# A change to a kernel

A Trainium2 kernel in raw Bass. Each change is traced through the code before it is run; then its result is given, and at the end why.

## The inputs

From the reference program:

~~~python
kernel_name = 'mk_decoder_postln_d1_seqx_r4_c4b664'
~~~

The reference program's inputs, by name, type and shape:

~~~text
x: float32 [4, 512, 512]
ctx_512: float32 [4, 512, 128]
L0_attn_time_decay: float32 [512]
L0_attn_time_first: float32 [512]
L0_attn_time_mix_key: float32 [1, 1, 512]
L0_attn_time_mix_value: float32 [1, 1, 512]
L0_attn_time_mix_receptance: float32 [1, 1, 512]
L0_attn_Wk: float32 [512, 512]
L0_attn_Wv: float32 [512, 512]
L0_attn_Wr: float32 [512, 512]
L0_attn_Wo: float32 [512, 512]
L0_xattn_Wq: float32 [128, 128]
L0_xattn_Wk: float32 [128, 128]
L0_xattn_gamma_raw: float32 []
L0_ffn_wq: float32 [512, 2048]
L0_ffn_bq: float32 [2048]
L0_ffn_wk: float32 [512, 2048]
L0_ffn_bk: float32 [2048]
L0_ffn_wv: float32 [512, 2048]
L0_ffn_bv: float32 [2048]
L0_ffn_wo: float32 [2048, 512]
L0_ffn_bo: float32 [512]
L0_ffn_ln1_w: float32 [512]
L0_ffn_ln1_b: float32 [512]
L0_ffn_ln2_w: float32 [512]
L0_ffn_ln2_b: float32 [512]
L0_ffn_w_gate: float32 [512, 4]
L0_ffn_we1: float32 [4, 512, 512]
L0_ffn_be1: float32 [4, 512]
L0_ffn_we2: float32 [4, 512, 512]
L0_ffn_be2: float32 [4, 512]
~~~

## The kernel

This version passes the check below. Parts that the changes do not touch are left out, as marked.

~~~python
from contextlib import ExitStack
import numpy as np
# ... lines 3 to 8 stand in the diff
P = 128
B, T, D = 4, 512, 512
C = D // P
TC = T // P
HEADS = 16
GH = 4
NG = HEADS // GH
E = 4
# ... lines 17 to 20 left out
RPG = ROUNDS // NG
KTH = (TOPK - 1) % 8
assert ROUNDS == RPG * NG
EPS = 1e-5
# ... lines 25 to 30 stand in the diff
                  ("ln1w", 4), ("ln1b", 4), ("ln2w", 4), ("ln2b", 4), ("be1", 16), ("gamma", 1)]:
    COL[_name] = _n
    _n += _w
NCOL = _n
def block_a(nc, dram, x1_d, sim_d):
    with ExitStack() as ctx:
        def sb(name, shape):
            return ctx.enter_context(nc.sbuf_tensor(name, shape, F32))
        def sem(name):
            return ctx.enter_context(nc.semaphore(name))
        W = sb("W", [P, 4, C, D])
# ... lines 42 to 45 left out
        xT = sb("xT", [P, C, T + 1])
        xr = sb("xr", [P, TC, D])
# ... lines 48 to 50 left out
        qk = sb("qkA", [P, 2, T])
# ... lines 52 to 69 left out
        z = sb("z", [P, TC, D])
        st = sb("stA", [P, TC, 6])
# ... lines 72 to 75 left out
        x1 = sb("x1A", [P, TC, D])
        ps = ctx.enter_context(nc.psum_tensor("psA", [P, 8, 512], F32))
        E1, E2S, E2, E1S = 0, 1, 2, 3
        Y = 6
# ... lines 80 to 97 left out
        s_y = sem("a_y")
# ... lines 99 to 106 left out
        def _(sp):
            sp.dma_start(xT[:, :, :], dram["xT"][0]).then_inc(s_xT, 16)
            sp.dma_start(vec[:, :], dram["vec"]).then_inc(s_const, 16)
            sp.dma_start(wqk[:, :, :], dram["wqkT"]).then_inc(s_const, 16)
            for i in range(4):
                sp.dma_start(W[:, i, :, :], dram["W"][i]).then_inc(s_const, 16)
            sp.sem_inc(s_x1o, 16)
            sp.sem_inc(s_simo, 16)
            with sp.Fori(0, B) as b:
                sp.wait_ge(s_mix, 12 * b + 18)
                sp.dma_start(xT[:, :, :], dram["xT"][(b + 1) % B]).then_inc(s_xT, 16)
                sp.wait_ge(s_sev, 6 * b + 6)
                sp.dma_start(sim_d[b], sim[:, :, :]).then_inc(s_simo, 16)
                sp.wait_ge(s_x1, b + 1)
                sp.dma_start(x1_d[b], x1[:, :, :]).then_inc(s_x1o, 16)
            sp.wait_ge(s_simo, 16 * B + 16)
            sp.wait_ge(s_x1o, 16 * B + 16)
            sp.wait_ge(s_xT, 16 * B + 16)
        @block.gpsimd
        def _(pool):
            nc.gpsimd.memset(mhalf[:, :], -0.5).then_inc(s_half, 1)
            pool.wait_ge(s_half, 1)
            pool.dma_start(cT[:, :], dram["cT"][0]).then_inc(s_cT, 16)
            pool.dma_start(xr[:, :, :], dram["x"][0]).then_inc(s_xr, 16)
            def ev_products(b, c):
# ... lines 132 to 134 left out
                nc.gpsimd.tensor_tensor(ev[:, i, :], ee[:, i, E2S, :], vs[:, i, :], ALU.mult).then_inc(s_ev, 1)
                nc.gpsimd.tensor_tensor(p2[:, i, :], ee[:, i, E2, :], vs[:, i, :], ALU.mult).then_inc(s_ev, 1)
            def sum_products(b, c):
                i = c % 2
                pool.wait_ge(s_scan, 4 * b + c + 1)
                nc.gpsimd.tensor_tensor(q1[:, i, :], ee[:, i, E1, :], Dn[:, i, 0:T], ALU.mult).then_inc(s_pq, 1)
                nc.gpsimd.tensor_tensor(p1[:, i, :], ee[:, i, E1, :], Nm[:, i, 0:T], ALU.mult).then_inc(s_pq, 1)
            with pool.Fori(0, B) as b:
# ... lines 143 to 148 left out
                pool.dma_start(cT[:, :], dram["cT"][(b + 1) % B]).then_inc(s_cT, 16)
# ... lines 150 to 152 left out
                pool.dma_start(xr[:, :, :], dram["x"][(b + 1) % B]).then_inc(s_xr, 16)
            pool.wait_ge(s_cT, 16 * B + 16)
            pool.wait_ge(s_xr, 16 * B + 16)
        @block.scalar
        def _(act):
# ... lines 158 to 160 left out
            act.sem_inc(s_vt, 2)
            def shift_parts(bm, c):
                act.wait_ge(s_mix, 12 * bm + 3 * c + 6)
                for m in range(3):
                    nc.scalar.mul(tmp[:, c % 2, m, :], xT[:, c, 0:T], omm[:, 4 * m + c:4 * m + c + 1]).then_inc(s_sh, 1)
            def chunk(b, c):
# ... lines 167 to 172 left out
                act.drain()
# ... lines 174 to 176 left out
                act.drain()
# ... lines 178 to 183 left out
            with act.Fori(0, B) as b:
# ... lines 185 to 187 left out
                for j in range(2):
                    act.wait_ge(s_sps, 6 * b + j + 1)
                    nc.scalar.copy(qk[:, j, :], ps[:, Y + j, :]).then_inc(s_sev, 1)
# ... lines 191 to 199 left out
        def _(dve):
# ... lines 201 to 205 left out
            v.tensor_scalar(omm[:, :], vec[:, 0:12], -1.0, 1.0, ALU.mult, ALU.add).then_inc(s_pre, 1)
            dve.wait_ge(s_pre, 5)
            v.tensor_scalar(td[:, :], td[:, :], -1.0, None, ALU.mult)
            dve.sem_inc(s_mix, 6)
            dve.sem_inc(s_dg, 2)
            dve.sem_inc(s_rw, 4)
            dve.sem_inc(s_z, 4)
            def mixes(bm):
                for c in range(C):
                    for m in range(3):
                        dve.wait_ge(s_sh, 12 * bm + 3 * c + m + 1)
                        v.scalar_tensor_tensor(mk[:, m, c, :], xT[:, c, 1:T + 1],
                                               vec[:, COL["mix"] + 4 * m + c:COL["mix"] + 4 * m + c + 1],
                                               tmp[:, c % 2, m, :], ALU.mult, ALU.add).then_inc(s_mix, 1)
            def exponents(b, c):
                k = ps[:, 3 * (c % 2), :]
                v.drain()
                dve.wait_ge(s_proj, 12 * b + 3 * c + 1)
                v.tensor_tensor_scan(Mx[:, 1:T + 1], td[:, c:c + 1].to_broadcast([P, T]), k, MX0, ALU.add, ALU.max)
                v.drain()
                v.scalar_tensor_tensor(dg[:, c % 2, 0, :], k, vec[:, COL["first"] + c:COL["first"] + c + 1],
                                       Mx[:, 0:T], ALU.add, ALU.subtract)
                v.scalar_tensor_tensor(dg[:, c % 2, 1, :], Mx[:, 0:T], td[:, c:c + 1], k, ALU.add,
                                       ALU.subtract).then_inc(s_dg, 1)
            def sums(b, c):
# ... lines 231 to 234 left out
                v.tensor_tensor_scan(Nm[:, i, 1:T + 1], ee[:, i, E1S, :], ev[:, i, :], 0.0, ALU.mult,
                                     ALU.add).then_inc(s_scan, 1)
            def outputs(b, c):
                i = c % 2
                v.drain()
# ... lines 240 to 242 left out
                v.drain()
                v.reciprocal(rec[:, :], den[:, :])
                v.scalar_tensor_tensor(num2[:, :], th[:, i, :], 1.0, num[:, :], ALU.add, ALU.mult)
                v.drain()
                v.scalar_tensor_tensor(rw[:, c, :], num2[:, :], 0.5, rec[:, :], ALU.mult,
                                       ALU.mult).then_inc(s_rw, 1)
            dve.wait_ge(s_xT, 16)
            mixes(0)
            with dve.Fori(0, B) as b:
# ... lines 252 to 263 left out
                v.drain()
                dve.wait_ge(s_xr, 16 * b + 16)
                for t in range(TC):
                    dve.wait_ge(s_y, 4 * b + t + 1)
                    v.tensor_tensor(z[:, t, :], ps[:, Y + t % 2, :], xr[:, t, :], ALU.add).then_inc(s_z, 1)
                    v.drain()
                    v.bn_stats(st[:, t, :], z[:, t, :])
                v.drain()
                for t in range(TC):
                    v.bn_aggr(mv[:, t, :], st[:, t, :])
                v.drain()
                v.tensor_scalar(var[:, :], mv[:, :, 1], EPS, None, ALU.add).then_inc(s_var, 1)
                dve.wait_ge(s_x1o, 16 * b + 16)
                dve.wait_ge(s_rstd, b + 1)
                for t in range(TC):
                    ins = v.tensor_scalar(x1[:, t, :], z[:, t, :], mv[:, t, 0:1], rstd[:, t:t + 1],
                                          ALU.subtract, ALU.mult)
                ins.then_inc(s_x1, 1)
        @block.tensor
        def _(pe):
            mm = nc.tensor.matmul
            pe.wait_ge(s_const, 96)
            def project(b, c):
# ... lines 287 to 290 left out
                for m in range(3):
                    for k in range(C):
                        ins = mm(ps[:, 3 * (c % 2) + m, :], W[:, m, k, c * P:(c + 1) * P], mk[:, m, k, :],
                                 start=(k == 0), stop=(k == C - 1))
                    ins.then_inc(s_proj, 1)
            with pe.Fori(0, B) as b:
# ... lines 297 to 299 left out
                for j in range(2):
                    pe.wait_ge(s_z, 4 * b + 3 + j)
                    mm(ps[:, Y + j, :], wqk[:, j, :], cT[:, :], start=True, stop=True).then_inc(s_sps, 1)
                pe.wait_ge(s_sev, 6 * b + 2)
                for t in range(TC):
                    if t >= 2:
                        pe.wait_ge(s_sev, 6 * b + t + 1)
                    mm(ps[:, Y + t % 2, :], qk[:, 0, t * P:(t + 1) * P], qk[:, 1, :], start=True,
# ... lines 308 to 312 left out
                for t in range(TC):
                    if t >= 2:
                        pe.wait_ge(s_z, 4 * b + t + 3)
                    for c in range(C):
                        ins = mm(ps[:, Y + t % 2, :], rw[:, c, t * P:(t + 1) * P], W[:, 3, c, :],
                                 start=(c == 0), stop=(c == C - 1))
# ... lines 319 to 326 stand in the diff
        ident = sb("ident", [P, P])
        rope = sb("rope", [P, 4, T])
        causal = sb("causal", [P, P])
        before = sb("before", [P, TC, E, E])
        bo = sb("bo", [P, D])
        wg = sb("wg", [P, C, E])
# ... lines 333 to 346 stand in the diff
        var = sb("var", [P, TC])
# ... lines 348 to 354 stand in the diff
        sx = Pr
        x1 = Vg
        nmax = sb("nmax", [P, TC])
        rsum = sb("rsum", [P, TC])
# ... lines 359 to 370 stand in the diff
        s_pre = sem("c_pre")
        s_half = sem("c_half")
        s_tkin = sem("c_tkin")
        s_tkdone = sem("c_tkdone")
# ... lines 375 to 377 left out
        s_xAT = sem("c_xAT")
        s_xATe = sem("c_xATe")
        s_var = sem("c_var")
        s_rstd = sem("c_rstd")
# ... lines 382 to 388 stand in the diff
        s_sh = sem("c_sh")
        s_rs = sem("c_rs")
        s_rope = sem("c_rope")
        s_S = sem("c_S")
        s_nm = sem("c_nm")
        s_P = sem("c_P")
        s_Pn = sem("c_Pn")
        s_T = sem("c_T")
        s_PT = sem("c_PT")
        s_PV = sem("c_PV")
# ... lines 399 to 405 stand in the diff
        s_comb = sem("c_comb")
        s_cT = sem("c_cT")
        s_cTe = sem("c_cTe")
        s_h1 = sem("c_h1")
        s_gel = sem("c_gel")
        s_y = sem("c_y")
        s_ye = sem("c_ye")
        s_fin = sem("c_fin")
        s_out = sem("c_out")
        block = ctx.enter_context(nc.Block())
        @block.sync
        def _(sp):
            sp.dma_start(tk[:, :, :], sim_d[0]).then_inc(s_tkin, 16)
            sp.dma_start(sx[:, :, :], sim_d[0]).then_inc(s_xin, 16)
            sp.dma_start(x1[:, :, :], x1_d[0]).then_inc(s_xin, 16)
            for dst, name in [(vec[:, :], "vec"), (ident[:, :], "ident"), (rope[:, :, :], "rope"),
# ... lines 422 to 472 stand in the diff
            act.wait_ge(s_const, 128)
# ... lines 474 to 484 stand in the diff
                bias = vec[:, bass.ds(COL["bq"] + 16 * a + n_head(hh), 1)]
                act.wait_ge(s_QK, 8 * G + 8 + 2 * hh + a + 1)
                act.wait_ge(s_rope, 2 * n + 1 + a)
                A(sh[0:64, a, :], ps[64:128, bank, :], ACT.Identity, bias=bias[64:128, :])
                A(sh[64:128, a, :], ps[0:64, bank, :], ACT.Identity, bias=bias[0:64, :]).then_inc(s_sh, 1)
            def exps(n):
                for t in range(TC):
                    act.wait_ge(s_nm, 4 * n + max(t, 1) + 1)
                    A(Pr[:, t, 0:(t + 1) * P], s_tile(t), ACT.Exp, bias=nmax[:, t:t + 1],
                      accum_out=rsum[:, t:t + 1]).then_inc(s_P, 1)
            def s_tile(t):
                return [ps[:, SA, 0:P], ps[:, SA, P:3 * P], ps[:, SB, 0:3 * P], ps[:, SC, 0:4 * P]][t]
            def pt_out(n):
                act.wait_ge(s_T, 3 * n + 1)
                nc.scalar.copy(PT[:, 0, :], ps[:, SA, :]).then_inc(s_PT, 1)
                act.wait_ge(s_T, 3 * n + 2)
                nc.scalar.copy(PT[:, 1, P:T], ps[:, SB, 0:3 * P])
                nc.scalar.copy(PT[:, 3, 3 * P:T], ps[:, SB, 3 * P:T]).then_inc(s_PT, 1)
# ... lines 503 to 520 stand in the diff
                with act.Fori(0, NG) as g:
                    G = b * NG + g
# ... lines 523 to 528 stand in the diff
                    for hh in range(GH):
                        n = 4 * G + hh
                        exps(n)
                        if hh == 0:
# ... lines 533 to 543 stand in the diff
                    A(lg[:, 2 + 2 * i, :, :], lg[:, 1 + 2 * i, :, :], ACT.Exp).then_inc(s_lgx, 1)
# ... lines 545 to 556 stand in the diff
            dve.wait_ge(s_const, 128)
            dve.wait_ge(s_pre, 1)
            v.tensor_scalar(gam[:, 0:1], gam[:, 2:3], 1.0, 0.125, ALU.add, ALU.mult)
            v.tensor_scalar(gam[:, 1:2], gam[:, 2:3], -0.5, 1.5, ALU.mult, ALU.add)
# ... lines 561 to 566 stand in the diff
                        v.max(m8[:, t, :], tk[:, t, :])
                    v.drain()
                    for t in tiles:
                        v.match_replace(tk[:, t, :], m8[:, t, :], tk[:, t, :], NEG)
                    v.drain()
            def layer_norm(k, src, dst):
                v.drain()
                for t in range(TC):
                    v.bn_stats(st[:, t, :], src[:, t, :])
                v.drain()
                for t in range(TC):
                    v.bn_aggr(mv[:, t, :], st[:, t, :])
                v.drain()
                v.tensor_scalar(var[:, :], mv[:, :, 1], EPS, None, ALU.add).then_inc(s_var, 1)
                dve.wait_ge(s_rstd, k)
                for t in range(TC):
                    ins = v.tensor_scalar(dst[:, t, :], src[:, t, :], mv[:, t, 0:1], rstd[:, t:t + 1],
                                          ALU.subtract, ALU.mult)
                return ins
            def s_tile(t):
                return [ps[:, SA, 0:P], ps[:, SA, P:3 * P], ps[:, SB, 0:3 * P], ps[:, SC, 0:4 * P]][t]
            def rotate(G, g, hh, a):
                n = 4 * G + hh
                bank = PJ + 2 * (hh % 2) + a
                dve.wait_ge(s_sh, 2 * n + a + 1)
                v.scalar_tensor_tensor(rc[:, a, :], ps[:, bank, :], vec[:, bass.ds(COL["bq"] + 16 * a + 4 * g + hh, 1)],
# ... lines 593 to 599 stand in the diff
                        dve.wait_ge(s_S, 4 * n + 2)
                    for t in (t0, t0 + 1):
                        if t0 == 2:
                            dve.wait_ge(s_S, 4 * n + t + 1)
                        diag = s_tile(t)[:, t * P:(t + 1) * P]
                        v.tensor_tensor(diag, diag, causal[:, :], ALU.add)
                    v.drain()
                    for t in (t0, t0 + 1):
                        v.tensor_reduce(nmax[:, t:t + 1], s_tile(t), AX.X, ALU.max, negate=True).then_inc(s_nm, 1)
            def normalise(n):
                for t0 in (0, 2):
                    dve.wait_ge(s_P, 4 * n + t0 + 2)
                    v.reciprocal(rinv[:, t0:t0 + 2], rsum[:, t0:t0 + 2])
                    v.drain()
                    for t in (t0, t0 + 1):
                        ins = v.tensor_scalar(Pr[:, t, 0:(t + 1) * P], Pr[:, t, 0:(t + 1) * P], rinv[:, t:t + 1],
                                              None, ALU.mult)
                ins.then_inc(s_Pn, 1)
            def threshold(k):
                v.drain()
                v.tensor_copy(thr[:, :], m8[:, :, KTH]).then_inc(s_tkdone, 1)
            def adjacency(k):
                for t in range(TC):
                    dve.wait_ge(s_xth, 4 * k + t + 1)
                    v.tensor_scalar(tx[:, t, :], tx[:, t, :], 1.0, None, ALU.add)
                v.drain()
                for t in range(TC):
                    v.scalar_tensor_tensor(sx[:, t, :], sx[:, t, :], thr[:, t:t + 1], tx[:, t, :], ALU.is_ge,
                                           ALU.mult).then_inc(s_xA, 1)
                v.drain()
            def symmetric(k):
                for t in range(TC):
                    dve.wait_ge(s_xAT, 4 * k + t + 1)
                    v.tensor_tensor(tx[:, t, :], ps[:, PJ + t, :], sx[:, t, :], ALU.add).then_inc(s_xATe, 1)
                v.drain()
                for t in range(TC):
                    v.tensor_scalar(tx[:, t, :], tx[:, t, :], gam[:, 0:1], None, ALU.mult)
                v.drain()
                for t in range(TC):
                    v.scalar_tensor_tensor(x2[:, t, :], x1[:, t, :], gam[:, 1:2], tx[:, t, :], ALU.mult, ALU.add)
            dve.wait_ge(s_tkin, 16)
            take_largest(range(TC), ROUNDS)
            threshold(0)
            adjacency(0)
# ... lines 644 to 649 stand in the diff
                with dve.Fori(0, NG) as g:
                    G = b * NG + g
                    dve.wait_ge(s_tkin, 16 * b + 32)
# ... lines 653 to 655 left out
                    for hh in range(GH):
# ... lines 657 to 662 left out
                            rotate(G, g, hh + 1, 1)
                        take_largest([hh], RPG - 2)
                    for t in range(TC):
# ... lines 666 to 671 stand in the diff
                def over(x):
                    return x.rearrange("p (t o) -> p t o", o=1).to_broadcast([P, TC, E])
                dve.wait_ge(s_lg, b + 1)
                v.tensor_copy(lg[:, 0, :, :], ps[:, SA, 0:TC * E].rearrange("p (t e) -> p t e", e=E))
                v.drain()
                v.tensor_reduce(r1[:, 0, :], lg[:, 0, :, :], AX.X, ALU.max)
                v.drain()
                v.tensor_tensor(lg[:, 1, :, :], lg[:, 0, :, :], over(r1[:, 0, :]), ALU.subtract).then_inc(s_lge, 1)
                dve.wait_ge(s_lgx, 2 * b + 1)
                v.tensor_reduce(r1[:, 1, :], lg[:, 2, :, :], AX.X, ALU.add)
                v.drain()
                v.reciprocal(r1[:, 2, :], r1[:, 1, :])
                v.drain()
                v.tensor_tensor(lg[:, 0, :, :], lg[:, 2, :, :], over(r1[:, 2, :]), ALU.mult)
                v.drain()
                v.tensor_reduce(r1[:, 3, :], lg[:, 0, :, :], AX.X, ALU.max)
                for j in range(E):
                    pj = lg[:, 0, :, j:j + 1].to_broadcast([P, TC, E])
                    v.tensor_tensor(cmp_[:, 0, :, :, j], pj, lg[:, 0, :, :], ALU.is_gt)
                    v.tensor_tensor(cmp_[:, 1, :, :, j], pj, lg[:, 0, :, :], ALU.is_equal)
                v.drain()
                v.tensor_tensor(cmp_[:, 2, :, :, :], cmp_[:, 1, :, :, :], before[:, :, :, :], ALU.mult)
                v.tensor_tensor(lg[:, 3, :, :], lg[:, 0, :, :], over(r1[:, 3, :]), ALU.subtract).then_inc(s_lge, 1)
                v.drain()
                v.tensor_tensor(cmp_[:, 1, :, :, :], cmp_[:, 0, :, :, :], cmp_[:, 2, :, :, :], ALU.add)
                v.drain()
                v.tensor_reduce(lg[:, 5, :, :], cmp_[:, 1, :, :, :], AX.X, ALU.add)
                v.drain()
                dve.wait_ge(s_lgx, 2 * b + 2)
                v.scalar_tensor_tensor(lg[:, 1, :, :], lg[:, 5, :, :], 2.0, lg[:, 4, :, :], ALU.is_lt, ALU.mult)
                v.drain()
                v.tensor_reduce(r1[:, 4, :], lg[:, 1, :, :], AX.X, ALU.add)
                v.drain()
                v.reciprocal(r1[:, 5, :], r1[:, 4, :])
                v.drain()
                v.tensor_tensor(lg[:, 5, :, :], lg[:, 1, :, :], over(r1[:, 5, :]), ALU.mult).then_inc(s_comb, 1)
                def add_expert(e):
                    for t in range(TC):
                        v.drain()
# ... lines 711 to 726 stand in the diff
                for t in range(TC):
                    v.tensor_tensor(h[:, t, :], x2[:, t, :], bo[:, :], ALU.add)
        @block.tensor
        def _(pe):
            mm = nc.tensor.matmul
            tr = nc.tensor.transpose
            pe.wait_ge(s_const, 128)
            pe.sem_inc(s_QK, 8)
            pe.sem_inc(s_V, 4)
# ... lines 736 to 748 stand in the diff
                        pe.wait_ge(s_Oe, 4 * G + 2 * hh + a + 1)
# ... lines 750 to 773 stand in the diff
                    ins = tr(ps[:, SA, t * P:(t + 1) * P], Pr[:, t, 0:P], ident[:, :])
                ins.then_inc(s_T, 1)
                for t in range(1, TC):
                    tr(ps[:, SB, (t - 1) * P:t * P], Pr[:, t, P:2 * P], ident[:, :])
                tr(ps[:, SB, 3 * P:T], Pr[:, 3, 3 * P:T], ident[:, :]).then_inc(s_T, 1)
                for t in range(2, TC):
                    ins = tr(ps[:, SC, (t - 2) * P:(t - 1) * P], Pr[:, t, 2 * P:3 * P], ident[:, :])
                ins.then_inc(s_T, 1)
            def weigh_values(G, n, hh):
                if hh == 0:
                    pe.wait_ge(s_Ve, 4 * G + 4)
                pe.wait_ge(s_OT, n + 1)
                for i, j in enumerate((0, 1, 3, 2)):
                    pe.wait_ge(s_PT, 3 * n + (1, 2, 2, 3)[i])
                    ins = mm(ps[:, PV, j * P:T], Vg[:, j, hh * P:(hh + 1) * P], PT[:, j, j * P:T], start=(i == 0),
                             stop=(i == 3), skip_group_check=True)
                ins.then_inc(s_PV, 1)
            def project_out(G, heads):
# ... lines 792 to 800 stand in the diff
                pe.wait_ge(s_xA, 4 * k + 4)
                for t in range(TC):
                    for m in range(TC):
                        ins = tr(ps[:, PJ + t, m * P:(m + 1) * P], sx[:, m, t * P:(t + 1) * P], ident[:, :])
                    ins.then_inc(s_xAT, 1)
            transposed_adjacency(0)
            transposed(0, 0)
# ... lines 808 to 857 stand in the diff
                    ins = tr(ps[0:E, SB, t * P:(t + 1) * P], lg[:, 5, t, :], ident[:, :])
                ins.then_inc(s_cT, 1)
                pe.wait_ge(s_cTe, b + 1)
                for t in range(TC):
                    mm(ps[:, SA + t, :], combT[:, t * P:(t + 1) * P], be2[:, :], start=True, stop=True).then_inc(s_y, 1)
                pe.wait_ge(s_gel, 16 * b + 8)
                transposed_adjacency(b + 1)
                expert_out(0)
                for e in range(1, E):
                    expert_in(e)
                    if e == E - 1:
                        pe.wait_ge(s_gel, 16 * b + 20)
                        transposed(b + 1, 0)
                    expert_out(e)
def decoder(nc, dram, out):
    x1_d = nc.dram_tensor("x1_scratch", (B, P, TC, D), F32, kind="Internal").ap()
    sim_d = nc.dram_tensor("sim_scratch", (B, P, TC, T), F32, kind="Internal").ap()
    block_a(nc, dram, x1_d, sim_d)
    block_c(nc, dram, x1_d, sim_d, out)
def rope_tables():
    f = np.float32
    inv = f(1.0) / np.power(f(10000.0), np.arange(0, P, 2, dtype=f) / f(P)).astype(f)
    ang = (np.arange(T, dtype=f)[:, None] * inv[None, :]).astype(f)
    ang = np.concatenate([ang, ang], 1).T
    cos, sin = np.cos(ang).astype(f), np.sin(ang).astype(f)
    sin[:P // 2] *= -1
    s = f(P ** -0.5)
    return np.ascontiguousarray(np.stack([cos * s, sin * s, cos, sin], 1))
def kernel(**inputs):
    from concourse import bacc
    from concourse.bass_utils import run_bass_kernel_spmd
    a = {k: np.asarray(v) for k, v in inputs.items()}
    def rows(w):
        return w.reshape(-1, P, w.shape[-1]).transpose(1, 0, 2)
    def feat(w):
        return w.reshape(-1, P).T
    def tokens(x):
        return x.reshape(B, TC, P, -1).transpose(0, 2, 1, 3)
    f = "L0_ffn_"
    r = "L0_attn_"
    vec = np.concatenate(
        [feat(a[r + "time_mix_" + n]) for n in ("key", "value", "receptance")]
        + [feat(a[r + "time_decay"]), feat(a[r + "time_first"])]
        + [feat(a[f + n]) for n in ("bq", "bk", "bv", "ln1_w", "ln1_b", "ln2_w", "ln2_b", "be1")]
# ... lines 902 to 907 stand in the diff
        "vec": vec,
        "wqkT": np.stack([a["L0_xattn_Wq"].T, a["L0_xattn_Wk"].T], 1),
        "W": np.stack([rows(a[r + n]) for n in ("Wk", "Wv", "Wr", "Wo")]),
        "x": tokens(a["x"]),
        "xT": np.pad(xT, ((0, 0), (0, 0), (0, 0), (1, 0))),
        "cT": a["ctx_512"].transpose(0, 2, 1),
        "ident": np.eye(P, dtype=np.float32),
        "rope": rope_tables(),
        "causal": np.where(q[None, :] > q[:, None], np.float32(NEG), np.float32(0)),
        "before": before,
# ... lines 918 to 929 stand in the diff
    dram = {k: nc.dram_tensor("in_" + k, w.shape, mybir.dt.from_np(w.dtype), kind="ExternalInput").ap()
            for k, w in arrays.items()}
    out = nc.dram_tensor("out_x", (B, P, TC, D), F32, kind="ExternalOutput").ap()
    decoder(nc, dram, out)
    res = run_bass_kernel_spmd(nc, [{"in_" + k: w for k, w in arrays.items()}], core_ids=[0])
    y = res.results[0]["out_x"]
    return y.transpose(0, 2, 1, 3).reshape(B, T, D)
~~~

## The check

Each version is built for the chip and then run in the instruction-level simulator with its race detector on. The run must end, and the outputs must be finite and agree with the reference within bounds. A version can fail by a data race, a semaphore race, a deadlock, NaN or inf, wrong values, a read of memory that it has not written, or a refusal by the build. The simulator fills memory that was never written with NaN and refuses most reads of bytes that still belong to an earlier tile. The race detector takes semaphore waits and drains, with what follows from them, as order. Queue order serves between TensorE's matmuls and transposes, except in the row-tile case below; on another engine it does not order a compute instruction's write after an earlier compute instruction's read, whatever the distance. It also counts as data races, when nothing orders them, two engines on one PSUM bank and 32-partition quadrant, reads included; two matmuls from different row tiles of one tiling mode into one bank and quadrant; and two Pool instructions in which different Q7 cores both read or both write the same 16 partitions, the cores being counted from each operand's start partition. A wait on an engine's compute instruction covers its earlier compute instructions. Most reads of SBUF or PSUM bytes last written under another tensor's name are refused, padding included.

## Change 1, to the kernel above

~~~diff
--- before.py
+++ after.py
@@ -3,6 +3,7 @@
 import concourse.bass as bass
 from concourse import mybir
 F32 = mybir.dt.float32
+F32R = mybir.dt.float32r
 ALU = mybir.AluOpType
 ACT = mybir.ActivationFunctionType
 AX = mybir.AxisListType
@@ -25,6 +26,9 @@
 SIM_SCALE = float(1.0 / (np.sqrt(np.float32(DM // XHEADS)) * XHEADS))
 NEG = -1e30
 MX0 = -1e38
+SETS = NG + E // 2
+MATS = 4 * SETS
+SLOTS = (2, 0, 1, 3)
 COL = {}
 _n = 0
 for _name, _w in [("mix", 12), ("decay", 4), ("first", 4), ("bq", 16), ("bk", 16), ("bv", 16),
@@ -319,8 +323,8 @@
                     ins.then_inc(s_y, 1)
 def block_c(nc, dram, x1_d, sim_d, out):
     with ExitStack() as ctx:
-        def sb(name, shape):
-            return ctx.enter_context(nc.sbuf_tensor(name, shape, F32))
+        def sb(name, shape, dt=F32):
+            return ctx.enter_context(nc.sbuf_tensor(name, shape, dt))
         def sem(name):
             return ctx.enter_context(nc.semaphore(name))
         vec = sb("vec", [P, NCOL])
@@ -333,14 +337,19 @@
         be2 = sb("be2", [E, D])
         gam = sb("gam", [P, 4])
         mhalf = sb("mhalf", [P, TC])
-        wa = sb("wa", [P, 4, C, GH * P])
-        we = sb("we", [P, 2, C, D])
+        ws = sb("ws", [P, 2, C * D])
+        wh = sb("wh", [P, 4, C, D], F32R)
+        wl = sb("wl", [P, 4, C, D], F32R)
+        wgh = sb("wgh", [P, C, E], F32R)
+        wgl = sb("wgl", [P, C, E], F32R)
         tk = sb("tk", [P, TC, T])
         m8 = sb("m8", [P, TC, 8])
         thr = sb("thr", [P, TC])
         x2 = sb("x2", [P, TC, D])
         xn = sb("xn", [P, TC, D])
-        xT = sb("xnT", [P, C, T])
+        xf = sb("xf", [P, 2, T])
+        xh = sb("xh", [P, C, T], F32R)
+        xl = sb("xl", [P, C, T], F32R)
         h = sb("h", [P, TC, D])
         st = sb("st", [P, TC, 6])
         mv = sb("mv", [P, TC, 2])
@@ -348,7 +357,6 @@
         rstd = sb("rstd", [P, TC])
         sh = sb("sh", [P, 2, T])
         rc = sb("rc", [P, 2, T])
-        rs_ = sb("rs_", [P, 2, T])
         qk = sb("qk", [P, 2, 2, T])
         Vg = sb("Vg", [P, TC, GH * P])
         Pr = sb("Pr", [P, TC, T])
@@ -359,12 +367,13 @@
         rinv = sb("rinv", [P, TC])
         PT = sb("PT", [P, TC, T])
         tx = PT
-        OT = sb("OT", [P, GH, T])
-        hm = sb("hm", [P, 2, C, T])
+        of = sb("of", [P, 2, T])
+        oh = sb("oh", [P, GH, T], F32R)
+        ol = sb("ol", [P, GH, T], F32R)
         lg = sb("lg", [P, 6, TC, E])
         r1 = sb("r1", [P, 6, TC])
         cmp_ = sb("cmp", [P, 3, TC, E, E])
-        combT = sb("combT", [E, T])
+        combT = rc[0:E, 0, :]
         ps = ctx.enter_context(nc.psum_tensor("ps", [P, 8, 512], F32))
         PJ, SA, SB, SC, PV = 0, 4, 5, 6, 7
         s_const = sem("c_const")
@@ -382,7 +391,13 @@
         s_xn = sem("c_xn")
         s_nT = sem("c_nT")
         s_nTe = sem("c_nTe")
-        s_w = [sem(f"c_w{i}") for i in range(4)]
+        s_ws = [sem(f"c_ws{i}") for i in range(2)]
+        s_wh = sem("c_wh")
+        s_split = sem("c_split")
+        s_xs = sem("c_xs")
+        s_Oh = sem("c_Oh")
+        s_Os = sem("c_Os")
+        s_hs = sem("c_hs")
         s_QK = sem("c_QK")
         s_V = sem("c_V")
         s_Ve = sem("c_Ve")
@@ -399,7 +414,6 @@
         s_OT = sem("c_OT")
         s_O = sem("c_O")
         s_Oe = sem("c_Oe")
-        s_we = [sem(f"c_we{i}") for i in range(2)]
         s_lg = sem("c_lg")
         s_lge = sem("c_lge")
         s_lgx = sem("c_lgx")
@@ -422,51 +436,82 @@
                               (causal[:, :], "causal"), (before[:, :, :, :], "before"), (bo[:, :], "bo"),
                               (wg[:, :, :], "wg"), (be2[:, :], "be2")]:
                 sp.dma_start(dst, dram[name]).then_inc(s_const, 16)
-            sp.sem_inc(s_out, 16)
+            def load(b, st, i):
+                sp.wait_ge(s_split, MATS * b + 4 * st + i + 1)
+                sp.dma_start(ws[:, i % 2, :], dram["wset"][st, i]).then_inc(s_ws[i % 2], 16)
+            sp.wait_ge(s_tkdone, 1)
+            sp.dma_start(tk[:, :, :], sim_d[1]).then_inc(s_tkin, 16)
             with sp.Fori(0, B) as b:
-                sp.wait_ge(s_tkdone, b + 1)
-                sp.dma_start(tk[:, :, :], sim_d[(b + 1) % B]).then_inc(s_tkin, 16)
                 with sp.Fori(0, NG) as g:
-                    G = b * NG + g
-                    sp.wait_ge(s_QK, 8 * G + 8)
-                    sp.dma_start(wa[:, 0, :, :], dram["wq"][g]).then_inc(s_w[0], 16)
-                    sp.dma_start(wa[:, 1, :, :], dram["wk"][g]).then_inc(s_w[1], 16)
-                    sp.wait_ge(s_O, 4 * G + 4)
-                    sp.dma_start(wa[:, 3, :, :], dram["wo"][g]).then_inc(s_w[3], 16)
+                    for i in range(4):
+                        load(b, g, i)
+                for i in range(4):
+                    load(b, NG, i)
                 sp.wait_ge(s_PV, 16 * b + 16)
                 sp.dma_start(sx[:, :, :], sim_d[(b + 1) % B]).then_inc(s_xin, 16)
                 sp.dma_start(x1[:, :, :], x1_d[(b + 1) % B]).then_inc(s_xin, 16)
-                for e in range(E):
-                    sp.wait_ge(s_h1, 16 * b + 4 * e + 4)
-                    sp.dma_start(we[:, 0, :, :], dram["we1"][e]).then_inc(s_we[0], 16)
-                    sp.wait_ge(s_y, 20 * b + 4 * e + (8 if e else 4))
-                    sp.dma_start(we[:, 1, :, :], dram["we2"][e]).then_inc(s_we[1], 16)
-                sp.wait_ge(s_fin, b + 1)
-                sp.dma_start(out[b], tx[:, :, :]).then_inc(s_out, 16)
-            sp.wait_ge(s_out, 16 * B + 16)
+                sp.wait_ge(s_tkdone, b + 2)
+                sp.dma_start(tk[:, :, :], sim_d[(b + 2) % B]).then_inc(s_tkin, 16)
+                for i in range(4):
+                    load(b, NG + 1, i)
+            sp.wait_ge(s_tkin, 16 * B + 32)
         @block.gpsimd
         def _(pool):
             nc.gpsimd.memset(mhalf[:, :], -0.5).then_inc(s_half, 1)
             pool.wait_ge(s_half, 1)
             pool.wait_ge(s_const, 128)
+            pool.sem_inc(s_split, 2)
+            pool.sem_inc(s_Os, 2)
             def root(n):
                 pool.wait_ge(s_var, n)
                 nc.gpsimd.tensor_tensor(rstd[:, :], var[:, :], mhalf[:, :], ALU.pow).then_inc(s_rstd, 1)
             def sines(n, a):
                 pool.wait_ge(s_sh, 2 * n + a + 1)
-                nc.gpsimd.tensor_tensor(rs_[:, a, :], sh[:, a, :], rope[:, 2 * a + 1, :], ALU.mult).then_inc(s_rs, 1)
+                nc.gpsimd.tensor_tensor(sh[:, a, :], sh[:, a, :], rope[:, 2 * a + 1, :], ALU.mult).then_inc(s_rs, 1)
+            def weight_lo(K, i):
+                pool.wait_ge(s_wh, K + 1)
+                nc.gpsimd.tensor_tensor(wl[:, SLOTS[i], :, :].rearrange("p c n -> p (c n)"), ws[:, i % 2, :],
+                                        wh[:, SLOTS[i], :, :].rearrange("p c n -> p (c n)"),
+                                        ALU.subtract).then_inc(s_split, 1)
+            def head_lo(n, hh):
+                pool.wait_ge(s_Oh, n + 1)
+                nc.gpsimd.tensor_tensor(ol[:, hh, :], of[:, hh % 2, :], oh[:, hh, :], ALU.subtract).then_inc(s_Os, 1)
+            for i in range(4):
+                weight_lo(i, i)
             root(1)
             root(2)
             with pool.Fori(0, B) as b:
                 with pool.Fori(0, NG) as g:
                     G = b * NG + g
-                    pool.wait_ge(s_V, 4 * G + 4)
-                    pool.dma_start(wa[:, 2, :, :], dram["wv"][g]).then_inc(s_w[2], 16)
-                    for hh in range(GH):
+                    K = MATS * b + 4 * g + 4
+                    def both_sines(hh):
                         sines(4 * G + hh, 0)
                         sines(4 * G + hh, 1)
-                for i in range(4):
-                    root(4 * b + i + 3)
+                    both_sines(0)
+                    both_sines(1)
+                    head_lo(4 * G, 0)
+                    weight_lo(K, 0)
+                    both_sines(2)
+                    head_lo(4 * G + 1, 1)
+                    both_sines(3)
+                    head_lo(4 * G + 2, 2)
+                    weight_lo(K + 1, 1)
+                    weight_lo(K + 2, 2)
+                    head_lo(4 * G + 3, 3)
+                    weight_lo(K + 3, 3)
+                K = MATS * b + 4 * NG + 4
+                root(4 * b + 3)
+                weight_lo(K, 0)
+                weight_lo(K + 1, 1)
+                weight_lo(K + 2, 2)
+                root(4 * b + 4)
+                weight_lo(K + 3, 3)
+                weight_lo(K + 4, 0)
+                root(4 * b + 5)
+                weight_lo(K + 5, 1)
+                weight_lo(K + 6, 2)
+                root(4 * b + 6)
+                weight_lo(K + 7, 3)
         @block.scalar
         def _(act):
             A = nc.scalar.activation
@@ -474,11 +519,14 @@
             A(gam[:, 2:3], vec[:, COL["gamma"]:COL["gamma"] + 1], ACT.Tanh, scale=0.5).then_inc(s_pre, 1)
             act.sem_inc(s_OT, 1)
             act.sem_inc(s_gel, 4)
+            act.sem_inc(s_out, 16)
             def col(name, i):
                 return vec[:, COL[name] + i:COL[name] + i + 1]
-            def swap_halves(n, head, a):
-                bank = ps[:, PJ + {0: 0, 1: 2, 2: 0, 3: 2}[n % 4 if isinstance(n, int) else 0], :]
-                return bank
+            def weight_hi(K, i):
+                act.wait_ge(s_ws[i % 2], 16 * K_half(K, i) + 16)
+                nc.scalar.copy(wh[:, SLOTS[i], :, :].rearrange("p c n -> p (c n)"), ws[:, i % 2, :]).then_inc(s_wh, 1)
+            def K_half(K, i):
+                return K + i // 2
             def swapped(G, hh, a):
                 n = 4 * G + hh
                 bank = PJ + 2 * (hh % 2) + a
@@ -503,18 +551,25 @@
                 act.wait_ge(s_T, 3 * n + 3)
                 nc.scalar.copy(PT[:, 2, 2 * P:T], ps[:, SC, 0:2 * P]).then_inc(s_PT, 1)
             def ot_out(n, g, hh):
+                act.wait_ge(s_Os, n + 1)
                 act.wait_ge(s_PV, n + 1)
-                A(OT[:, hh, :], ps[:, PV, :], ACT.Identity,
+                A(of[:, hh % 2, :], ps[:, PV, :], ACT.Identity,
                   bias=vec[:, bass.ds(COL["bv"] + 4 * g + hh, 1)]).then_inc(s_OT, 1)
+                act.drain()
+                nc.scalar.copy(oh[:, hh, :], of[:, hh % 2, :]).then_inc(s_Oh, 1)
             def normed(b, which, lnw, lnb):
                 for c in range(C):
+                    if c >= 2:
+                        act.wait_ge(s_xs, 8 * b + 4 * which + c - 1)
                     act.wait_ge(s_nT, 8 * b + 4 * which + c + 1)
-                    A(xT[:, c, :], ps[:, PJ + c, :], ACT.Identity, bias=col(lnb, c),
+                    A(xf[:, c % 2, :], ps[:, PJ + c, :], ACT.Identity, bias=col(lnb, c),
                       scale=col(lnw, c)).then_inc(s_nTe, 1)
             def half_tanh(k):
                 act.wait_ge(s_xin, 32 * k + 32)
                 for t in range(TC):
                     A(tx[:, t, :], sx[:, t, :], ACT.Tanh, scale=0.5).then_inc(s_xth, 1)
+            for i in range(4):
+                weight_hi(0, i)
             half_tanh(0)
             normed(0, 0, "ln1w", "ln1b")
             with act.Fori(0, B) as b:
@@ -523,6 +578,7 @@
                     def n_head(hh):
                         return 4 * g + hh
                     act.wait_ge(s_out, 16 * b + 16)
+                    K2 = MATS // 2 * b + 2 * g + 2
                     for hh in range(2):
                         swapped(G, hh, 0)
                         swapped(G, hh, 1)
@@ -533,11 +589,17 @@
                             for t in range(TC):
                                 act.wait_ge(s_V, 4 * G + 4 + t + 1)
                                 nc.scalar.copy(Vg[:, t, :], ps[:, PJ + t, :]).then_inc(s_Ve, 1)
+                            weight_hi(K2, 0)
                         if 1 <= hh < 3:
                             swapped(G, hh + 1, 0)
                             swapped(G, hh + 1, 1)
                         pt_out(n)
                         ot_out(n, g, hh)
+                        if hh == 2:
+                            weight_hi(K2, 1)
+                            weight_hi(K2, 2)
+                    act.wait_ge(s_O, 4 * G + 8)
+                    weight_hi(K2, 3)
                 normed(b, 1, "ln2w", "ln2b")
                 for i in range(2):
                     act.wait_ge(s_lge, 2 * b + i + 1)
@@ -545,12 +607,21 @@
                 half_tanh(b + 1)
                 act.wait_ge(s_cT, b + 1)
                 nc.scalar.copy(combT[:, :], ps[0:E, SB, :]).then_inc(s_cTe, 1)
+                K2 = MATS // 2 * b + 2 * NG + 2
                 for e in range(E):
                     for i in range(C):
+                        act.wait_ge(s_hs, 16 * b + 4 * e + i + 3)
                         act.wait_ge(s_h1, 16 * b + 4 * e + i + 5)
-                        A(hm[:, e % 2, i, :], ps[:, PJ + i, :], ACT.Gelu,
+                        A(of[:, i % 2, :], ps[:, PJ + i, :], ACT.Gelu,
                           bias=col("be1", 4 * e + i)).then_inc(s_gel, 1)
-                normed(b + 1, 0, "ln1w", "ln1b")
+                    if e == E - 1:
+                        normed(b + 1, 0, "ln1w", "ln1b")
+                    weight_hi(K2 + 2 * (e // 2), 2 * (e % 2))
+                    act.wait_ge(s_y, 20 * b + 4 * e + 12)
+                    weight_hi(K2 + 2 * (e // 2), 2 * (e % 2) + 1)
+                act.wait_ge(s_fin, b + 1)
+                act.dma_start(out[b], tx[:, :, :]).then_inc(s_out, 16)
+            act.wait_ge(s_out, 16 * B + 16)
         @block.vector
         def _(dve):
             v = nc.vector
@@ -561,6 +632,22 @@
             dve.sem_inc(s_rope, 2)
             dve.sem_inc(s_Oe, 4)
             dve.sem_inc(s_ye, 4)
+            dve.sem_inc(s_hs, 4)
+            v.tensor_copy(wgh[:, :, :], wg[:, :, :])
+            v.drain()
+            v.tensor_tensor(wgl[:, :, :], wg[:, :, :], wgh[:, :, :], ALU.subtract)
+            def split_normed(k, which):
+                for c in range(C):
+                    dve.wait_ge(s_nTe, 8 * k + 4 * which + c + 1)
+                    v.tensor_copy(xh[:, c, :], xf[:, c % 2, :])
+                    v.drain()
+                    v.tensor_tensor(xl[:, c, :], xf[:, c % 2, :], xh[:, c, :], ALU.subtract).then_inc(s_xs, 1)
+            def split_hidden(b, e):
+                for i in range(C):
+                    dve.wait_ge(s_gel, 16 * b + 4 * e + i + 5)
+                    v.tensor_copy(oh[:, i, :], of[:, i % 2, :])
+                    v.drain()
+                    v.tensor_tensor(ol[:, i, :], of[:, i % 2, :], oh[:, i, :], ALU.subtract).then_inc(s_hs, 1)
             def take_largest(tiles, rounds):
                 for _ in range(rounds):
                     for t in tiles:
@@ -593,7 +680,7 @@
                                        rope[:, 2 * a, :], ALU.add, ALU.mult)
                 v.drain()
                 dve.wait_ge(s_rs, 2 * n + a + 1)
-                v.tensor_tensor(qk[:, hh % 2, a, :], rc[:, a, :], rs_[:, a, :], ALU.add).then_inc(s_rope, 1)
+                v.tensor_tensor(qk[:, hh % 2, a, :], rc[:, a, :], sh[:, a, :], ALU.add).then_inc(s_rope, 1)
             def maxima(n):
                 for t0 in (0, 2):
                     if t0 == 0:
@@ -644,6 +731,7 @@
             symmetric(0)
             layer_norm(1, x2, x2)
             layer_norm(2, x2, xn).then_inc(s_xn, 1)
+            split_normed(0, 0)
             for t in range(TC):
                 v.tensor_tensor(h[:, t, :], x2[:, t, :], bo[:, :], ALU.add)
             with dve.Fori(0, B) as b:
@@ -666,6 +754,7 @@
                         dve.wait_ge(s_O, 4 * G + t + 5)
                         v.tensor_tensor(h[:, t, :], ps[:, PJ + t, :], h[:, t, :], ALU.add).then_inc(s_Oe, 1)
                 layer_norm(4 * b + 3, h, xn).then_inc(s_xn, 1)
+                split_normed(b, 1)
                 for t in range(TC):
                     v.tensor_tensor(h[:, t, :], x2[:, t, :], h[:, t, :], ALU.add)
                 threshold(b + 1)
@@ -711,16 +800,21 @@
                         dve.wait_ge(s_y, 20 * b + 4 * e + t + 9)
                         v.scalar_tensor_tensor(h[:, t, :], ps[:, SA + t, :], lg[:, 5, t, e:e + 1], h[:, t, :],
                                                ALU.mult, ALU.add).then_inc(s_ye, 1)
+                adjacency(b + 1)
                 for t in range(TC):
                     dve.wait_ge(s_y, 20 * b + t + 5)
                     v.tensor_tensor(h[:, t, :], ps[:, SA + t, :], h[:, t, :], ALU.add).then_inc(s_ye, 1)
-                adjacency(b + 1)
+                split_hidden(b, 0)
                 symmetric(b + 1)
                 add_expert(0)
+                split_hidden(b, 1)
                 layer_norm(4 * b + 4, x2, x2)
                 add_expert(1)
+                split_hidden(b, 2)
                 layer_norm(4 * b + 5, x2, xn).then_inc(s_xn, 1)
                 add_expert(2)
+                split_hidden(b, 3)
+                split_normed(b + 1, 0)
                 add_expert(3)
                 layer_norm(4 * b + 6, h, tx).then_inc(s_fin, 1)
                 v.drain()
@@ -736,13 +830,22 @@
             pe.sem_inc(s_O, 4)
             pe.sem_inc(s_h1, 4)
             pe.sem_inc(s_y, 4)
+            def product(dst, terms, first=True, last=True):
+                for j, (ah, al, bh, bl) in enumerate(terms):
+                    start, stop = first and j == 0, last and j == len(terms) - 1
+                    mm(dst, ah, bh, start=start, stop=False, skip_group_check=True)
+                    mm(dst, ah, bl, start=False, stop=False, skip_group_check=True)
+                    ins = mm(dst, al, bh, start=False, stop=stop, skip_group_check=True)
+                return ins
+            def ready(K):
+                pe.wait_ge(s_split, K + 3)
             def transposed(b, which):
                 pe.wait_ge(s_xn, 2 * b + which + 1)
                 for c in range(C):
                     for t in range(TC):
                         ins = tr(ps[:, PJ + c, t * P:(t + 1) * P], xn[:, t, c * P:(c + 1) * P], ident[:, :])
                     ins.then_inc(s_nT, 1)
-            def project_qk(G, hh):
+            def project_qk(G, K, hh):
                 for a in range(2):
                     bank = PJ + 2 * (hh % 2) + a
                     if hh < 2:
@@ -750,24 +853,21 @@
                     else:
                         pe.wait_ge(s_Ve, 4 * G + 2 * (hh - 2) + a + 1)
                     if hh == 0:
-                        pe.wait_ge(s_w[a], 16 * G + 16)
-                    for k in range(C):
-                        ins = mm(ps[:, bank, :], wa[:, a, k, hh * P:(hh + 1) * P], xT[:, k, :], start=(k == 0),
-                                 stop=(k == C - 1))
-                    ins.then_inc(s_QK, 1)
+                        ready(K + 1 + a)
+                    cols = slice(hh * P, (hh + 1) * P)
+                    product(ps[:, bank, :], [(wh[:, a, k, cols], wl[:, a, k, cols], xh[:, k, :], xl[:, k, :])
+                                             for k in range(C)]).then_inc(s_QK, 1)
             def scores(n, hh):
                 pe.wait_ge(s_rope, 2 * n + 4)
                 q, k = qk[:, hh % 2, 0, :], qk[:, hh % 2, 1, :]
                 for t, dst in enumerate([ps[:, SA, 0:P], ps[:, SA, P:3 * P], ps[:, SB, 0:3 * P], ps[:, SC, 0:4 * P]]):
                     mm(dst, q[:, t * P:(t + 1) * P], k[:, 0:(t + 1) * P], start=True, stop=True).then_inc(s_S, 1)
             def values(G):
-                pe.wait_ge(s_w[2], 16 * G + 16)
                 for t in range(TC):
                     pe.wait_ge(s_rope, 8 * G + t + 3)
-                    for k in range(C):
-                        ins = mm(ps[:, PJ + t, :], xT[:, k, t * P:(t + 1) * P], wa[:, 2, k, :], start=(k == 0),
-                                 stop=(k == C - 1))
-                    ins.then_inc(s_V, 1)
+                    rows = slice(t * P, (t + 1) * P)
+                    product(ps[:, PJ + t, :], [(xh[:, k, rows], xl[:, k, rows], wh[:, 2, k, :], wl[:, 2, k, :])
+                                               for k in range(C)]).then_inc(s_V, 1)
             def transpose_probs(n):
                 pe.wait_ge(s_Pn, n + 1)
                 for t in range(TC):
@@ -792,9 +892,10 @@
                 for t in range(TC):
                     if heads[0] == 0:
                         pe.wait_ge(s_rope, 8 * G + t + 7)
-                    for hh in heads:
-                        ins = mm(ps[:, PJ + t, :], OT[:, hh, t * P:(t + 1) * P], wa[:, 3, hh, :], start=(hh == 0),
-                                 stop=(hh == GH - 1), skip_group_check=True)
+                    rows = slice(t * P, (t + 1) * P)
+                    ins = product(ps[:, PJ + t, :], [(oh[:, hh, rows], ol[:, hh, rows], wh[:, 3, hh, :],
+                                                      wl[:, 3, hh, :]) for hh in heads],
+                                  first=heads[0] == 0, last=heads[-1] == GH - 1)
                     if heads[-1] == GH - 1:
                         ins.then_inc(s_O, 1)
             def transposed_adjacency(k):
@@ -808,50 +909,52 @@
             with pe.Fori(0, B) as b:
                 with pe.Fori(0, NG) as g:
                     G = b * NG + g
-                    pe.wait_ge(s_nTe, 8 * b + 4)
-                    project_qk(G, 0)
-                    project_qk(G, 1)
+                    K = MATS * b + 4 * g
+                    pe.wait_ge(s_xs, 8 * b + 4)
+                    project_qk(G, K, 0)
+                    project_qk(G, K, 1)
                     for hh in range(GH):
                         n = 4 * G + hh
                         scores(n, hh)
                         if hh == 0:
                             values(G)
                         elif hh < 3:
-                            project_qk(G, hh + 1)
+                            project_qk(G, K, hh + 1)
                         else:
-                            pe.wait_ge(s_w[3], 16 * G + 16)
-                            pe.wait_ge(s_OT, n + 1)
+                            ready(K + 3)
+                            pe.wait_ge(s_Os, n + 2)
                             project_out(G, range(3))
                         transpose_probs(n)
                         weigh_values(G, n, hh)
-                    pe.wait_ge(s_OT, 4 * G + 5)
+                    pe.wait_ge(s_Os, 4 * G + 6)
                     project_out(G, [3])
                 transposed(b, 1)
-                pe.wait_ge(s_nTe, 8 * b + 8)
-                for t in range(TC):
-                    for k in range(C):
-                        ins = mm(ps[:, SA, t * E:(t + 1) * E], xT[:, k, t * P:(t + 1) * P], wg[:, k, :],
-                                 start=(k == 0), stop=(k == C - 1))
+                pe.wait_ge(s_xs, 8 * b + 8)
+                for t in range(TC):
+                    rows = slice(t * P, (t + 1) * P)
+                    ins = product(ps[:, SA, t * E:(t + 1) * E], [(xh[:, k, rows], xl[:, k, rows], wgh[:, k, :],
+                                                                  wgl[:, k, :]) for k in range(C)])
                 ins.then_inc(s_lg, 1)
+                KE = MATS * b + 4 * NG
                 def expert_in(e):
-                    pe.wait_ge(s_we[0], 64 * b + 16 * e + 16)
+                    ready(KE + 2 * e)
+                    slot = (2, 1)[e % 2]
                     for i in range(C):
                         pe.wait_ge(s_gel, 16 * b + 4 * e + i + 1)
                         if e == 1:
                             pe.wait_ge(s_xATe, 4 * b + i + 5)
-                        for k in range(C):
-                            ins = mm(ps[:, PJ + i, :], we[:, 0, k, i * P:(i + 1) * P], xT[:, k, :], start=(k == 0),
-                                     stop=(k == C - 1))
-                        ins.then_inc(s_h1, 1)
+                        cols = slice(i * P, (i + 1) * P)
+                        product(ps[:, PJ + i, :], [(wh[:, slot, k, cols], wl[:, slot, k, cols], xh[:, k, :],
+                                                    xl[:, k, :]) for k in range(C)]).then_inc(s_h1, 1)
                 def expert_out(e):
-                    pe.wait_ge(s_we[1], 64 * b + 16 * e + 16)
-                    pe.wait_ge(s_gel, 16 * b + 4 * e + 8)
+                    ready(KE + 2 * e + 1)
+                    slot = (0, 3)[e % 2]
+                    pe.wait_ge(s_hs, 16 * b + 4 * e + 8)
                     for t in range(TC):
                         pe.wait_ge(s_ye, 20 * b + 4 * e + t + 5)
-                        for i in range(C):
-                            ins = mm(ps[:, SA + t, :], hm[:, e % 2, i, t * P:(t + 1) * P], we[:, 1, i, :],
-                                     start=(i == 0), stop=(i == C - 1))
-                        ins.then_inc(s_y, 1)
+                        rows = slice(t * P, (t + 1) * P)
+                        product(ps[:, SA + t, :], [(oh[:, i, rows], ol[:, i, rows], wh[:, slot, i, :],
+                                                    wl[:, slot, i, :]) for i in range(C)]).then_inc(s_y, 1)
                 expert_in(0)
                 pe.wait_ge(s_comb, b + 1)
                 for t in range(TC):
@@ -902,6 +1005,10 @@
         + [np.broadcast_to(a["L0_xattn_gamma_raw"].reshape(1, 1), (P, 1))], axis=1)
     xT = a["x"].reshape(B, T, C, P).transpose(0, 3, 2, 1)
     groups = (C, P, NG, GH * P)
+    by_group = np.stack([a[f + n].reshape(groups).transpose(2, 1, 0, 3) for n in ("wv", "wq", "wk")]
+                        + [a[f + "wo"].reshape(NG, GH, P, D).transpose(0, 2, 1, 3)], 1)
+    by_expert = np.stack([w.reshape(E, C, P, D).transpose(0, 2, 1, 3) for w in (a[f + "we1"], a[f + "we2"])], 1)
+    by_expert = by_expert.reshape(E // 2, 4, P, C, D)
     before = np.broadcast_to((np.arange(E)[None, :] < np.arange(E)[:, None]).astype(np.float32), (P, TC, E, E))
     q = np.arange(P)
     arrays = {
@@ -918,12 +1025,7 @@
         "bo": np.broadcast_to(a[f + "bo"], (P, D)),
         "wg": rows(a[f + "w_gate"]),
         "be2": a[f + "be2"],
-        "wq": a[f + "wq"].reshape(groups).transpose(2, 1, 0, 3),
-        "wk": a[f + "wk"].reshape(groups).transpose(2, 1, 0, 3),
-        "wv": a[f + "wv"].reshape(groups).transpose(2, 1, 0, 3),
-        "wo": a[f + "wo"].reshape(NG, GH, P, D).transpose(0, 2, 1, 3),
-        "we1": np.stack([rows(w) for w in a[f + "we1"]]),
-        "we2": np.stack([rows(w) for w in a[f + "we2"]]),
+        "wset": np.concatenate([by_group, by_expert]).reshape(SETS, 4, P, C * D),
     }
     arrays = {k: np.ascontiguousarray(w) for k, w in arrays.items()}
     nc = bacc.Bacc("TRN2", target_bir_lowering=False, num_devices=1)
~~~

### Trace

Step 1. The hunks, in order.
- Constants: `F32R`; `SETS` = 4 + 2 = 6; `MATS` = 24; `SLOTS = (2, 0, 1, 3)`.
- Tensors: `ws`, `wh`, `wl`, `wgh`, `wgl`, `xf`, `xh`, `xl`, `of`, `oh`, `ol` come in; `wa`, `we`, `xT`, `rs_`, `OT`, `hm` go; `combT` becomes a slice of `rc`.
- Semaphores: `s_ws[2]`, `s_wh`, `s_split`, `s_xs`, `s_Oh`, `s_Os`, `s_hs` replace `s_w`, `s_we`.
- SP: weight loads go through `load`; the `tk` load moves; the output store goes to ACT.
- Pool: `weight_lo`, `head_lo`, and `sines` in place in `sh`.
- ACT: `weight_hi`, a two-slot `of` and `xf`, and the output DMA.
- DVE: `split_normed`, `split_hidden`; `adjacency(b + 1)` moves up.
- PE: `product` makes three matmuls per term; `ready` waits on `s_split`.
- Host: one array `wset` of shape (6, 4, P, 2048).

Step 2. Space. Large tensors in KiB: rope 8, bo 2, be2 2, ws 16, wh 32, wl 32, tk 8, x2 8, xn 8, xf 4, xh 8, xl 8, h 8, sh 4, rc 4, qk 8, Vg 8, Pr 8, PT 8, of 4, oh 8, ol 8, which is 204 KiB = 208896 B. Small ones: vec 404, ident 512, causal 512, before 256, wg/wgh/wgl 192, gam and mhalf 32, m8 128, thr 16, st 96, mv 32, var and rstd 32, nmax/rsum/rinv 48, lg 384, r1 96, cmp 768, which is 3508 B. The total is 212404 B. The Trainium skill puts usable space at about 208 KiB = 212992 B per partition. About 400 B remain, and rounding the small tensors to 32 B costs near 140 B. It fits narrowly.

Step 3. Is the host order right? The group set stacks wv, wq, wk, wo for i = 0..3, and `SLOTS` sends them to 2, 0, 1, 3. PE reads `wh[:, a]` for q and k, slot 2 for values and slot 3 for output. The expert reshape gives we1 even, we2 even, we1 odd, we2 odd in slots 2, 0, 1, 3, matching `(2, 1)[e % 2]` and `(0, 3)[e % 2]`. Correct.

Step 4. Can `ws` be overwritten early? Load L = 24b + 4st + i waits for `s_split` ≥ L + 1. With the starting 2, this means split L - 2 is done, the last reader of that slot. `weight_lo` L waits for `s_wh` ≥ L + 1, so ACT's read precedes it. The ring holds.

Step 5. Are `wh` slots overwritten while PE reads them? Slot 2 is rewritten after `act.wait_ge(s_V, 4 * G + 4 + t + 1)` has covered all values. Slots 0 and 1 follow `ot_out` of head 2, whose `s_PV` wait covers the earlier `project_qk(G, K, 3)`. Slot 3 follows `s_O` ≥ 4G + 8. In the experts, slots 2 and 1 follow the last `s_h1` wait of e, and slots 0 and 3 follow `s_y` ≥ 20b + 4e + 12, which is 4 starting + 4 from `be2` + 4(e + 1). All are closed.

Step 6. `of` and `xf` rings. `ot_out` for n waits for `s_Os` ≥ n + 1, so head n - 2 is subtracted. A gelu of running index j waits for `s_hs` ≥ j + 3 with 4 at the start, so split j - 2 is done. `normed` waits for `s_xs` ≥ 8b + 4·which + c - 1 for c ≥ 2, which is split c - 2. Its first two columns follow `s_nT`, which PE raises only after `s_xs` ≥ 8b + 4 for the second norm. For the next batch's first norm, PE has passed `s_xs` ≥ 8b + 8. Ordered.

Step 7. Aliases. `sh` is rewritten only after `act.wait_ge(s_rope, 2 * n + 1 + a)`, which covers DVE's read. `combT` in `rc` is written by ACT after `s_cT`, which follows `s_comb` and so every `rotate`. `tx` is stored after `s_fin`, and the next writer through `PT` sits behind `s_out` ≥ 16b + 16.

Step 8. Does the expert phase close a cycle? PE needs `s_gel` ≥ 16b + 8 before `transposed_adjacency(b + 1)`. Gelu 2 and 3 need `split_hidden(b, 0)` on DVE. DVE reaches it after `adjacency` (fed by `half_tanh`, already issued) and the four `be2` sums. No cycle. `split_hidden(b, 3)` comes after `add_expert(2)`, which PE satisfies with `expert_out(2)` before `expert_in(3)`. Also free.

Step 9. Weight counts, by hand. SP issues loads only in its loop: 16 for the groups, 4 for `load(b, NG, i)`, 4 for `load(b, NG + 1, i)`. That is 24 per trip and 96 in four trips, indices 0..95. Before and after the loop there is no `load`. Each `s_ws` semaphore receives 48 increments of 16, ending at 768.
ACT consumes indices 0..3 before its loop (`for i in range(4): weight_hi(0, i)`), then per trip 16 in the groups and 8 in the experts: 4 + 96 = 100.

Step 10. First trip, b = 0: g = 0 has K2 = 2, waiting for half 2, load 4, present. Experts have K2 = 10: e = 0 needs half 10 (loads 20, 21), e = 1 half 11, e = 2 half 12, loads 24 and 25. SP issues these as `load(1, 0, i)` at the start of its next trip; it waits on nothing from the batch's end, so they arrive. Middle trips are the same.

Step 11. Last trip, b = 3: K2 = 36 + 8 + 2 = 46. With e = 0, the wait is 16·46 + 16 = 752. With e = 1 it is 768, the final value. With e = 2, `weight_hi(K2 + 2 * (e // 2), 0)` is `weight_hi(48, 0)` and waits for `s_ws[0]` ≥ 784. Could anything else raise `s_ws[0]`? Only `load` names it, and SP has left its loop for `sp.wait_ge(s_tkin, 16 * B + 32)`. The value stays 768.

Step 12. Consequence. ACT stops before the gelus of e = 3, so `s_gel` never reaches 16·3 + 20 and PE stops in its last expert. `s_fin` and `out[3]` never come. Pool also waits in `weight_lo` for index 96, needing `s_wh` ≥ 97.

Step 13. Remaining places. SP's final `s_tkin` target is 96: one load at the start, one before the loop and four inside give 6·16. In `product`, start is set only on the first matmul of a bank's group, and the split project_out carries on with `first=False`. The gate groups are opened and finished one after another in bank SA, so a later start does not disturb an unfinished sum. The `float32r` tensors are written under that dtype by ACT, DVE and Pool.

Step 14. Weighing. No race was found on the way, and the space sum fits by a small margin. The missing loads 96..99 are certain on every schedule: the wait for 784 faces a final 768. The forecast is a hang in the last batch.

Verdict before the run: it deadlocks (chance of passing: 4 in 100).

### Result

The version deadlocked.

~~~text
DeadlockException: Deadlock detected!
simulate(): machine quiescent with 11 timeline(s) still parked — deadlock:
  The program has branches, so an instruction said to be still to come may never run.
  Core 0: ACT is stuck at I-1627 (TensorCopy, kernel.py:527): c_ws0 (Sem140) is 768 and must be >= 784. Everything found on this core that adds to it has run; SP I-860 (DMACopy, kernel.py:441) is the last in program order.
  Core 0: PE is stuck at I-4062 (FusedRegOps, just before kernel.py:846): c_gel (Sem171) is 64 and must be >= 68. ACT I-1532 (Activation, kernel.py:615) adds 1 on each pass of its loop, and ACT is stuck in that loop at I-1627; 15 more instructions would add to it.
  Core 0: PL is stuck at I-1014 (TensorTensor, kernel.py:473): c_wh (Sem142) is 96 and must be >= 97. ACT I-1223 (TensorCopy, kernel.py:527) adds 1 on each pass of its loop, and ACT is stuck in that loop at I-1627; 11 more instructions would add to it.
  Core 0: DVE is stuck at I-2
~~~

## Trying a fix

Step 11 found this fault: `c_ws0` at 768 against 784 is `weight_hi(48, 0)` on ACT; step 12 covers the parked PE (64 of 68) and Pool (96 of 97). The repair must supply loads 96 to 99 after SP's loop; every index inside it keeps its partner.

~~~diff
--- before.py
+++ after.py
@@ -455,4 +455,6 @@
                 for i in range(4):
                     load(b, NG + 1, i)
+            for i in range(4):
+                load(B, 0, i)
             sp.wait_ge(s_tkin, 16 * B + 32)
         @block.gpsimd
~~~

The four loads wait for `s_split` at 97 to 100, so the ring order holds, and each `s_ws` semaphore ends at 800. ACT's last two waits are exactly 800, and Pool's last target, `s_wh` at 100, is met. No space is added, and the unused final weight set is fully consumed by ACT and Pool. What remains is the unseen end of the last batch: a race or a value outside its bound that the hang hid. Chance of passing: 86 in 100.

The patched version passed the check.

The run confirms that the check passes with loads 96 to 99 added; the patched version was not run on a chip. The patch cures the fault, undoes no line of the change and adds no order inside the loop. Its price is four added loads: one set that ACT and Pool split and no product reads. Another place to mend is the last trip: its eight expert-phase conversions on ACT and Pool include these four indices, which could be left out there.

## Why change 1 failed

The deciding rule is the code's own counting, confirmed by the message: a wait for at least a count ends only if the instructions that raise the semaphore, over all trips and what surrounds them, reach it. Before the change, each weight load and the PE wait for it stood in the same trip with the same index, so no engine consumed a set ahead of its loader. A chip would hang too, since no instruction can raise `s_ws[0]` to the value awaited.

The trace in hindsight. The forecast was right, and for the real cause: steps 9 to 11 decided it, and step 12 named the PE and Pool waits that the message prints. The narrow space sum of step 2 is settled as far as the build goes, since the version was built and simulated. The ordering arguments in steps 4 to 8 agree with the patched version, which keeps those lines and passed. The runs showed no second fault.

To carry over. When one engine raises a semaphore in its loop and another waits for it in a loop of its own, and either also does part of the work before or after its loop, count producer and consumer calls over prologue, all trips and epilogue, and compare the last wait value with the semaphore's final value.
